# A change to a kernel

A Trainium2 kernel in raw Bass. Each change is traced through the code before it is run; then its result is given, and at the end why.

## The inputs

From the reference program:

~~~python
kernel_name = 'mk_early_fusion_d1_tok_img768_r4_c4f79b'
~~~

The reference program's inputs, by name, type and shape:

~~~text
x: float32 [4, 3, 96, 96]
txt: float32 [4, 512, 192]
L0_tok_curve: int32 [256, 2]
L0_tok_proj_w: float32 [192, 3]
L0_tok_proj_b: float32 [192]
L0_attn_Wq: float32 [192, 768]
L0_attn_Wk: float32 [192, 768]
L0_attn_Wv: float32 [192, 384]
L0_attn_Wg: float32 [192, 384]
L0_attn_Wo: float32 [384, 192]
L0_attn_gn_weight: float32 [384]
L0_attn_gn_bias: float32 [384]
L0_ffn_P: float32 [8, 192, 16]
L0_ffn_C: float32 [8, 64, 16]
L0_ffn_W1: float32 [8, 64, 16, 32]
L0_ffn_b1: float32 [8, 64, 32]
L0_ffn_W2: float32 [8, 64, 32, 16]
L0_ffn_b2: float32 [8, 64, 16]
L0_ffn_G1: float32 [128, 64]
L0_ffn_g1b: float32 [64]
L0_ffn_G2: float32 [64, 192]
L0_ffn_g2b: float32 [192]
~~~

## The kernel

This version passes the check below. Parts that the changes do not touch are left out, as marked.

~~~python
from contextlib import ExitStack
import concourse.bass as bass
from concourse import mybir
F32 = mybir.dt.float32
BF16 = mybir.dt.bfloat16
I32 = mybir.dt.int32
ALU = mybir.AluOpType
ACT = mybir.ActivationFunctionType
AXX = mybir.AxisListType.X
P = 128
B, CIN, IMG = 4, 3, 96
NPATCH, TXT, D = 256, 512, 192
D2 = D - P
T = NPATCH + TXT
CH = T // P
TILES = B * CH
PAIRS = TILES // 2
H, DQK, DV = 6, 128, 64
QK = H * DQK
HV = H * DV
VP = HV // P
S, R, M, TOPK, HID, GH = 8, 16, 64, 4, 32, 64
BLK = 512
NBLK = B * T // BLK
NIT = NBLK * 4
# ... lines 26 to 31 stand in the diff
def ds(start, size):
    return bass.ds(start, size)
def fused_layer(nc, t):
    out = t["out"]
    w1_parts = nc.dram_tensor("w1_parts", (3, P, M * HID), BF16, kind="Internal").ap()
    b1_parts = nc.dram_tensor("b1_parts", (3, P, P), BF16, kind="Internal").ap()
    z_parts = nc.dram_tensor("z_parts", (3, P, B * T), BF16, kind="Internal").ap()
    w_parts = nc.dram_tensor("w_parts", (3, S * M, B * T), BF16, kind="Internal").ap()
    with ExitStack() as ctx:
        def alloc(stack, name, shape, dt=F32):
            return stack.enter_context(nc.sbuf_tensor(name, shape, dt))
        def sb(name, shape, dt=F32):
            return alloc(ctx, name, shape, dt)
        def sem(name):
            return ctx.enter_context(nc.semaphore(name))
        h = sb("h", [P, TILES + 2, D])
        ident = sb("ident", [P, P])
        stats = sb("stats", [P, TILES + 2, 6])
        mean = sb("mean", [P, TILES + 2])
        rstd = sb("rstd", [P, TILES + 2])
        gns = sb("gns", [P, TILES, VP, 6])
        lns = sb("lns", [P, 4, TILES + 2])
        with ExitStack() as region:
# ... lines 55 to 61 stand in the diff
            sc = alloc(region, "sc", [P, S, M + 4])
            mr = alloc(region, "mr", [P, S, M + 4])
            dist = alloc(region, "dist", [P, S * M + S * TOPK])
            taken = alloc(region, "taken", [P, S, M])
            wn = alloc(region, "wn", [P, S, M])
        gap = ctx.enter_context(nc.sbuf_tensor("region_one", [P, 2 * TILES * VP * P], F32))
        with ExitStack() as region:
# ... lines 69 to 74 left out
            t2 = alloc(region, "t2", [P, 4, H, DQK])
            qkT = alloc(region, "qkT", [P, 4, H, P])
            pT = alloc(region, "pT", [P, 2, H, P])
            vn = alloc(region, "vn", [P, 2, H, DV])
            state = alloc(region, "state", [P, 2, H, DV])
# ... lines 80 to 86 stand in the diff
            iota_p = alloc(region, "iota_p", [P, 1])
            iota_x = alloc(region, "iota_x", [P, IMG])
            row_hot = alloc(region, "row_hot", [IMG, NPATCH])
            col_hot = alloc(region, "col_hot", [P, 2, IMG])
# ... lines 91 to 93 left out
        w1st = sb("w1st", [P, S, M * HID], BF16)
        zT = sb("zT", [P, B * T])
        w2cur = sb("w2cur", [P, 8, 4, 32])
        b2w = sb("b2w", [P, 4, P])
        sel = sb("sel", [96, 8, P], BF16)
        cblk = sb("cblk", [P, S * M])
        pw = sb("pw", [P, 2, P])
        g1 = sb("g1", [P, 2, GH])
        g1b = sb("g1b", [GH, 1])
        g2 = sb("g2", [GH + 1, D])
        uT = sb("uT", [GH + 1, BLK])
        wo = sb("wo", [P, VP, D])
        gnw = sb("gnw", [P, VP])
        gnb = sb("gnb", [P, VP])
        halves = sb("halves", [P, P])
        gmv = sb("gmv", [P, B, VP, 2])
# ... lines 110 to 116 stand in the diff
        top8 = sb("top8", [P, S, 8])
        top4 = sb("top4", [P, S, TOPK])
        norm = sb("norm", [P, 2, S])
# ... lines 120 to 133 stand in the diff
            return ps[p0:p1, n * 512 + a:n * 512 + b]
        block = ctx.enter_context(nc.Block())
        names = ("ld_img ld_text ld_attn ld_late ld_w1 ld_scr st_w1 st_z zero hot seen picked_s pix_t pixt_s img image "
                 "st1 ln_var ln_std ln_done xn_d xn_t xn_e "
                 "q0 q1 k0 k1 v0 v1 g0 g1s rq0 rq1 rk0 rk1 ve0 ve1 ge0 ge1 aq0 aq1 ak0 ak1 tq0 tq1 tk0 tk1 "
                 "eq0 eq1 ek0 ek1 sc0 sc1 m0 m1 st0s st1s o0 o1 oe0 oe1 se0 se1 reset dchain "
                 "gn_in gn_m gn_dev gn_v gn_std gn_done yn yg_d wo_s res "
# ... lines 141 to 150 stand in the diff
        def settle(eng):
            eng.wait_ge(s["ready"], 1)
        @block.sync
        def _(sp):
            sp.dma_start(curve_bc[:, :, :], _bcast(t["curve"], IMG)).then_inc(s["ld_img"], 16)
# ... lines 156 to 161 left out
            sp.dma_start(ident[:, :], t["ident"]).then_inc(s["ld_img"], 16)
            for b in range(B):
# ... lines 164 to 188 stand in the diff
                             w1_parts[k].rearrange("(s r) n -> r s n", r=R)).then_inc(s["ld_scr"], 16)
# ... lines 190 to 200 stand in the diff
                    sp.dma_start(w_parts[k, :, ds(tile * P, P)].rearrange("(g p) n -> p g n", p=P),
                                 wp[:, k, :, :]).then_inc(s["w_stored"], 16)
            def load_stack(i, par, blk, a, kt):
                for n, k in enumerate((0, 0, 1, 0, 2, 1)):
                    sp.dma_start(zst[R * n:R * n + R, ds(par, 1), :, :].rearrange("p o j n -> p (o j) n"),
                                 z_parts[k, ds(a * (4 * R), 4 * R), ds(blk * BLK, BLK)]
                                 .rearrange("(j r) n -> r j n", r=R)).then_inc(s["stack"], 16)
                for k in range(3):
                    sp.dma_start(wst[32 * k:32 * k + 32, ds(par, 1), :, :].rearrange("p o j n -> p (o j) n"),
                                 _gate_rows(w_parts, k, a, kt, blk)).then_inc(s["stack"], 16)
            def load_w2(i, combo, half):
# ... lines 212 to 240 stand in the diff
                    sp.wait_ge(s["fin_h"], LENT + blk + 1)
                    for x in range(2):
                        sp.dma_start(out[ds(bb * 2 + x, 1), ds(cb * 2 * P, 2 * P), :]
                                     .rearrange("o (k p) e -> p (o k) e", p=P),
                                     h[:, ds(blk * 4 + x, 3), :][:, 0:3:2, :]).then_inc(s["stored"], 16)
            sp.wait_ge(s["stored"], 16 * 2 * NBLK)
        @block.tensor
        def _(pe):
            pe.wait_ge(s["ld_img"], 16 * 7)
            pe.wait_ge(s["hot"], 1)
            for n in range(2):
                for k in range(3):
                    mm = pe.matmul(bank(3 * n + k, 0, 384), row_hot[:, n * P:n * P + P],
# ... lines 254 to 256 left out
            for n in range(2):
                mm = pe.transpose(bank(6, n * P, n * P + P, 0, B * CIN + 1), pix[:, n, :], ident[:, :])
            mm.then_inc(s["pix_t"], 1)
            pe.wait_ge(s["pixt_s"], 1)
            for n in range(2):
                for k in range(2):
                    mm = pe.matmul(bank(2 * n + k, 0, 384), pixT[:, n, :], wblk[:, 384 * k:384 * k + 384],
                                   start=True, stop=True)
            mm.then_inc(s["img"], 1)
            def xn_turn(n):
                pe.wait_ge(s["xn_d"], n + 1)
                for x in range(2):
                    pe.transpose(bank(4, x * P, x * P + P), xn[:, x, 0:P], ident[:, :])
                    mm = pe.transpose(bank(4, (2 + x) * P, (3 + x) * P, 0, D2), xn[:, x, P:D], ident[:, :])
# ... lines 271 to 274 left out
            def wide(to, x, col, n, name):
                for a in range(0, n, 512):
# ... lines 277 to 279 left out
                    mm = pe.matmul(bank(to + a // 512, 0, w), xnT[0:D2, x, 1, :], wcat[0:D2, 1, col + a:col + a + w],
                                   start=False, stop=True)
                mm.then_inc(s[name], 1)
            def values_gates(to, x):
                wide(to, x, 2 * QK, HV, f"v{x}")
                for g in range(VP):
                    col = 2 * QK + HV + g * P
# ... lines 287 to 360 left out
            pe.matmul(bank(0, 0, 24), halves[:, :], gmv[:, :, :, :].rearrange("p b g k -> p (b g k)"),
                      start=True, stop=True).then_inc(s["gn_m"], 1)
# ... lines 363 to 384 stand in the diff
                pe.wait_ge(s["y_begun"], LENT + tile)
                pe.wait_ge(s["zc"], tile + 1)
                pe.matmul(bank(7), zcur[:, :], cblk[:, :], start=True, stop=True).then_inc(s["s_full"], 1)
            def turn_gates(tile):
                pe.wait_ge(s["p_w"], LENT + tile + 1)
                for g in range(4):
                    mm = pe.transpose(bank(7, g * P, g * P + P),
                                      wn[:, 2 * g:2 * g + 2, :].rearrange("p s m -> p (s m)"), ident[:, :])
# ... lines 393 to 459 stand in the diff
                    mm = pe.matmul(bank(0, 0, 512, 0, GH), g1[:, a, :], ysum[:, ds(i * 2 + a + 1, 1), :]
                                   .rearrange("p o n -> p (o n)"), start=(a == 0), stop=(a == 1))
                mm.then_inc(s["fin_u"], 1)
                pe.wait_ge(s["fin_g"], i + 1)
                pe.wait_ge(s["fin_h"], LENT + i)
                for n in range(4):
                    mm = pe.matmul(bank(1 + n, 0, D), uT[:, n * P:n * P + P], g2[:, :], start=True, stop=True)
# ... lines 467 to 472 stand in the diff
            for n in range(2):
                for k in range(2):
# ... lines 475 to 480 stand in the diff
                act.wait_ge(s["xn_t"], LENT + n + 1)
                act.copy(xnT[:, :, 0, :], bank(4, 0, 2 * P).rearrange("p (x n) -> p x n", x=2))
# ... lines 483 to 488 stand in the diff
                    for x in range(2):
                        act.wait_ge(s["g0" if x == 0 else "g1s"], k + 1)
                        act.activation(gate[:, ds(k * 2 + x, 1), :, :].rearrange("p o g n -> p (o g n)"),
                                       bank(5 + 2 * x, 0, 384), ACT.Silu).then_inc(s[f"ge{x}"], 1)
                    xn_out(k + 1)
                    for x, kind in ((0, 1), (1, 0), (0, 0), (1, 1)):
                        what = "qk"[kind]
                        act.wait_ge(s[f"t{what}{x}"], k + 1)
                        act.wait_ge(s[f"o{x}"], LENT + k)
# ... lines 498 to 540 stand in the diff
                act.wait_ge(s["p_taken"], LENT + tile)
                act.wait_ge(s["p_dist"], LENT + tile)
                act.copy(sc[:, :, 0:M], bank(7).rearrange("p (s m) -> p s m", m=M)).then_inc(s["s_copied"], 1)
            def exps(tile):
                act.wait_ge(s["p_dist"], LENT + tile + 1)
                act.activation(dist[:, :], dist[:, :], ACT.Exp).then_inc(s["e_done"], 1)
            def high_part(tile):
                act.wait_ge(s["t_full"], LENT + tile + 1)
                act.wait_ge(s["w_stored"], LENT + 48 * tile)
                act.copy(wp[:, 0, :, :].rearrange("p g n -> p (g n)"), bank(7)).then_inc(s["hi_done"], 1)
                act.wait_ge(s["b2_full"], LENT + tile)
                act.copy(wT[:, :, :].rearrange("p g n -> p (g n)"), bank(7)).then_inc(s["wT_done"], 1)
            def begin_sums(tile, blk, col):
# ... lines 554 to 572 stand in the diff
                        exps(i + LEAD)
                    if prep and n == 6:
# ... lines 575 to 581 stand in the diff
            with act.Fori(NIT - LEAD, NIT) as i:
                iteration(i, False)
            with act.Fori(0, NBLK) as i:
                act.wait_ge(s["fin_u"], i + 1)
                act.wait_ge(s["fin_o"], LENT + i)
# ... lines 587 to 589 left out
        def _(dve):
            links = [0]
            def link(ins):
                links[0] += 1
                ins.then_inc(s["dchain"], 1)
                dve.wait_ge(s["dchain"], links[0])
            dve.memset(h[:, TILES:TILES + 2, :], 0.0)
            dve.memset(stats[:, TILES:TILES + 2, :], 0.0)
            link(dve.memset(pix[:, :, :], 1.0))
            dve.wait_ge(s["ld_img"], 16 * 7)
            dve.tensor_scalar(row_hot[:, :], curve_bc[:, :, 1], iota_p[0:IMG, 0:1], None, ALU.is_equal).then_inc(s["hot"], 1)
            link(dve.tensor_copy(curve_f[:, :, :], curve_n[:, :, :]))
# ... lines 602 to 607 stand in the diff
                                       ps[:, 3 * n * 512:(3 * n + 3) * 512].rearrange("p (k f) -> p k f", k=3)[:, :, 0:384]
                                       .rearrange("p k (b x) -> p k b x", x=IMG),
                                       _mid2(col_hot[:, n, :], 3, 4), ALU.mult))
                ins = dve.tensor_reduce(pix[:, n, 0:B * CIN], picked.rearrange("p (n x) -> p n x", x=IMG), AXX, ALU.add)
# ... lines 612 to 614 left out
            def moments(n, extra):
# ... lines 616 to 619 left out
                link(dve.tensor_tensor(lns[:, 0, :], lns[:, 1, :], lns[:, 1, :], ALU.mult))
                link(dve.tensor_tensor(lns[:, 1, :], st[:, :, 2], st[:, :, 5], ALU.add))
                link(dve.tensor_scalar(lns[:, 1, :], lns[:, 1, :], 1.0 / D, EPS, ALU.mult, ALU.add))
                dve.scalar_tensor_tensor(lns[:, 2, :], lns[:, 0, :], 0.25, lns[:, 1, :], ALU.mult,
# ... lines 624 to 629 stand in the diff
                dve.bn_stats(stats[:, ds(i, 1), :].rearrange("p o k -> p (o k)"),
                             h[:, ds(i, 1), :].rearrange("p o e -> p (o e)")).then_inc(s["st1"], 1)
            dve.wait_ge(s["st1"], TILES)
            moments(1, 0)
            def xn_make(n):
                dve.wait_ge(s["xn_t"], LENT + n)
                for x in range(2):
                    ins = dve.tensor_scalar(xn[:, x, :], h[:, ds(n * 2 + x, 1), :].rearrange("p o e -> p (o e)"),
# ... lines 638 to 645 left out
            def rotate(x, kind, k, c):
# ... lines 647 to 656 left out
                dve.tensor_tensor(t2[:, n, :, hd:], src[:, :, 0:hd], table(c, 2 * kind + 1, hd, DQK),
                                  ALU.mult).then_inc(s[f"r{what}{x}"], 1)
            def values(x, k, c):
                dve.wait_ge(s[f"v{x}"], k + 1)
# ... lines 661 to 666 stand in the diff
                dve.wait_ge(s["se1"], LENT + bb * CH)
                dve.memset(state[:, :, :, :], 0.0).then_inc(s["reset"], 1)
                with dve.Fori(0, CH) as c:
# ... lines 670 to 692 left out
                    for x in range(2):
                        dve.wait_ge(s[f"oe{x}"], LENT + k + 1)
                        for g in range(VP):
                            ins = dve.bn_stats(gns[:, ds(k * 2 + x, 1), g, :].rearrange("p o k -> p (o k)"),
                                               oT[:, ds(k * 2 + x, 1), g, :].rearrange("p o n -> p (o n)"))
                    ins.then_inc(s["st1"], 1)
            dve.wait_ge(s["st1"], TILES + PAIRS)
            attention_over(dve)
            for b in range(B):
                first = 12 * (b // 2) + b % 2
# ... lines 703 to 711 stand in the diff
            dve.tensor_tensor(gtmp[:, 1, :, :], gtmp[:, 0, :, :], gtmp[:, 0, :, :], ALU.mult).then_inc(s["gn_dev"], 1)
            link(dve.tensor_scalar(gtmp[:, 4, :, :], m1[:, :, :, 1], EPS, None, ALU.add))
            link(dve.tensor_copy(gtmp[:, 5, :, :], m1[:, :, :, 0]))
# ... lines 715 to 765 stand in the diff
                dve.tensor_copy(zcur[:, :], zT[:, ds(tile * P, P)]).then_inc(s["zc"], 1)
            def carry_waits():
                dve.memset(carrier[:, :], 0.0)
            def search(tile):
                dve.wait_ge(s["s_copied"], tile + 1)
                dve.wait_ge(s["p_dist"], LENT + tile)
                dve.wait_ge(s["p_taken"], LENT + tile)
                carry_waits()
                for g in range(S):
                    ins = dve.max(top8[:, g, :], sc[:, g, 0:M])
# ... lines 776 to 782 left out
                for g in range(S):
                    ins = dve.match_replace(mr[:, g, :], top8[:, g, :], sc[:, g, :], TAKEN)
                ins.then_inc(s["t_mr"], 1)
            def normaliser(tile):
                dve.wait_ge(s["e_done"], tile + 1)
                dve.wait_ge(s["p_w"], LENT + tile)
                dve.tensor_reduce(norm[:, 0, :], dist[:, S * M:].rearrange("p (s k) -> p s k", k=TOPK), AXX,
                                  ALU.add).then_inc(s["n_done"], 1)
                dve.wait_ge(s["n_done"], LENT + tile * 3 + 1)
# ... lines 792 to 810 stand in the diff
                dve.wait_ge(s["y_begun"], LENT + begun)
                v = ysum[:, slot, :].rearrange("p o n -> p (o n)")
                dve.tensor_tensor(v, bank(6), v, ALU.add).then_inc(s["y_kept"], 1)
            def iteration(i, prep):
                for n in range(8):
                    for j in range(4):
# ... lines 817 to 834 stand in the diff
            with dve.Fori(NIT - LEAD, NIT) as i:
                iteration(i, False)
            keep_sums(NIT, slice(12, 13), TILES)
            dve.wait_ge(s["y_kept"], LENT + NIT + 1)
            dve.memset(carrier[:, :], 0.0).then_inc(s["fin_y"], NBLK)
# ... lines 840 to 843 left out
                dve.tensor_tensor(v, src, v, ALU.add).then_inc(s["fin_h"], 1)
        @block.gpsimd
        def _(pool):
# ... lines 847 to 857 left out
            def gates(tile):
                pool.wait_ge(s["p_em"], LENT + tile)
                pool.wait_ge(s["n_done"], LENT + tile * 3)
# ... lines 861 to 866 left out
                pool.wait_ge(s["t_mr"], LENT + tile + 1)
                pool.tensor_tensor(taken[:, :, :], sc[:, :, 0:M], mr[:, :, 0:M], ALU.subtract).then_inc(s["p_taken"], 1)
                pool.wait_ge(s["p_taken"], LENT + tile + 1)
                pool.wait_ge(s["e_done"], tile + 1)
                pool.wait_ge(s["t_full"], LENT + tile)
                pool.tensor_tensor(taken[:, :, :], dist[:, 0:S * M].rearrange("p (s m) -> p s m", m=M),
                                   taken[:, :, :], ALU.mult).then_inc(s["p_em"], 1)
# ... lines 874 to 879 stand in the diff
                pool.wait_ge(s["mid_done"], tile + 1)
                pool.tensor_tensor(wp[:, 2, :, :], wr[:, :, :], wp[:, 1, :, :], ALU.subtract).then_inc(s["lo_done"], 1)
            pool.wait_ge(s["ready"], 1)
# ... lines 883 to 895 left out
def constants():
# ... lines 897 to 913 left out
    sel = np.zeros((3, 32, 8, 4, HID))
# ... lines 915 to 930 left out
    cblk = np.zeros((S, R, S, M), f)
# ... lines 932 to 935 left out
    b2 = np.zeros((2, M, 4, 4, 32), f)
    for k in range(S):
        b2[k % 2, :, k // 2, k % 4, 0:R] = g["L0_ffn_b2"][k]
    g1 = np.zeros((4, 32, 2, GH), f)
# ... lines 940 to 964 left out
~~~

## The check

Each version is built for the chip and then run in the instruction-level simulator with its race detector on. The run must end, and the outputs must be finite and agree with the reference within bounds. A version can fail by a data race, a semaphore race, a deadlock, NaN or inf, wrong values, a read of memory that it has not written, or a refusal by the build. The simulator fills memory that was never written with NaN and refuses most reads of bytes that still belong to an earlier tile.

## Change 1, to the kernel above

~~~diff
--- before.py
+++ after.py
@@ -26,6 +26,8 @@
 LEAD = 5
 LENT = 1
 UNITS = 32
+RING = 16
+AHEAD = 6
 TAKEN = -2.0 ** 100
 FILLER = -2.0 ** 101
 EPS = 1e-5
@@ -55,7 +57,6 @@
             oT = alloc(region, "oT", [P, TILES, VP, P])
             gate = alloc(region, "gate", [P, TILES, VP, P])
         with ExitStack() as region:
-            ring = alloc(region, "ring", [P, 8, BLK])
             ysum = alloc(region, "ysum", [P, 13, BLK])
             zst = alloc(region, "zst", [P, 2, 4, BLK], BF16)
             wst = alloc(region, "wst", [P, 2, 4, BLK], BF16)
@@ -80,7 +81,11 @@
             xn = alloc(region, "xn", [P, 2, D])
             xnT = alloc(region, "xnT", [P, 2, 2, P])
             xim = t1[0:IMG, 0:2, :, :].rearrange("p a h d -> p (a h d)")[:, 0:B * CIN * IMG]
-            picked = t2[:, 0:2, :, :].rearrange("p a h d -> p (a h d)")[:, 0:B * CIN * IMG]
+            picked = pT[:, :, :, :].rearrange("p a h d -> p (a h d)")[:, 0:B * CIN * IMG]
+            w1f = t2[:, :, :, :].rearrange("p a h d -> p (a h d)")[:, 0:M * HID]
+            w1p = qkT[:, :, :, :].rearrange("p a h d -> p (a h d)").bitcast(BF16).rearrange("p (k n) -> p k n", k=3)
+            b1f = vn[:, 0, 0:2, :].rearrange("p a h -> p (a h)")
+            b1p = vn[:, 1, :, :].rearrange("p a h -> p (a h)").bitcast(BF16)[:, 0:3 * P].rearrange("p (k n) -> p k n", k=3)
             curve_bc = alloc(region, "curve_bc", [IMG, NPATCH, 2], I32)
             curve_n = alloc(region, "curve_n", [P, 2, 2], I32)
             curve_f = alloc(region, "curve_f", [P, 2, 2])
@@ -110,7 +115,7 @@
         gtmp = sb("gtmp", [P, 6, B, VP])
         gscale = sb("gscale", [P, B, VP])
         gbias = sb("gbias", [P, B, VP])
-        yg = sb("yg", [P, 2, VP, P])
+        yg = sb("yg", [P, 4, VP, P])
         zcur = sb("zcur", [P, P])
         carrier = sb("carrier", [P, 1])
         act_carrier = sb("act_carrier", [P, 1])
@@ -120,14 +125,12 @@
         wp = sb("wp", [P, 3, 4, P], BF16)
         wr = sb("wr", [P, 4, P])
         wT = sb("wT", [P, 4, P])
-        w1f = sb("w1f", [P, M * HID])
-        w1p = sb("w1p", [P, 3, M * HID], BF16)
-        b1f = sb("b1f", [P, P])
-        b1p = sb("b1p", [P, 3, P], BF16)
-        zp = sb("zp", [P, 3, BLK], BF16)
-        zr = sb("zr", [P, BLK])
-        x2 = sb("x2", [P, 4, D])
-        x2T = sb("x2T", [P, 2, BLK])
+        with ExitStack() as region:
+            zp = alloc(region, "zp", [P, 3, BLK], BF16)
+            zr = alloc(region, "zr", [P, BLK])
+            x2 = alloc(region, "x2", [P, 4, D])
+            x2T = alloc(region, "x2T", [P, 2, BLK])
+        ring = sb("ring", [P, RING, BLK])
         del gap
         ps = ctx.enter_context(nc.psum_tensor("ps", [P, 8 * 512], F32))
         def bank(n, a=0, b=512, p0=0, p1=P):
@@ -141,10 +144,10 @@
                  "x2_d x2_t x2_e z_s z_hi z_r z_mid z_lo b_hi b_r b_mid "
                  "a_full a_free w_full w_free w2_done y_done y_kept zc s_full s_copied t_top t_mr p_dist p_taken e_done "
                  "n_done p_em p_w t_full hi_done r_done mid_done lo_done w_stored stack w2_lo w2_hi wT_done b2_full y_begun sel_cast "
-                 "ready fin_y fin_u fin_g fin_o fin_h stored").split()
+                 "ready cleared w1_lo fin_y fin_u fin_g fin_o fin_h stored").split()
         s = {n: sem(n) for n in names}
         lent = ("oe0 se0 oe1 se1 m0 m1 o0 o1 aq0 aq1 ak0 ak1 x2_e x2_t z_s res wo_s y_begun "
-                "t_mr p_dist p_taken b2_full w_stored st_z fin_o fin_h s_full p_w lo_done t_full p_em n_done w2_done y_kept w_full xn_t").split()
+                "t_mr p_dist p_taken b2_full w_stored st_z fin_o fin_h s_full p_w lo_done t_full p_em n_done w2_done y_kept w_full xn_t z_r z_lo").split()
         def attention_over(eng):
             for n in ("oe0", "oe1", "se0", "se1", "ge0", "ge1", "xn_e"):
                 eng.wait_ge(s[n], PAIRS + (n == "xn_e") + LENT * (n in lent))
@@ -164,25 +167,25 @@
                 first = 12 * (b // 2) + 4 + b % 2
                 sp.dma_start(h[:, first:first + 7:2, :],
                              t["txt"][b].rearrange("(c p) e -> p c e", p=P)).then_inc(s["ld_text"], 16)
+            sp.dma_start(w1f, t["w1"]).then_inc(s["ld_w1"], 16)
+            sp.dma_start(b1f, t["b1"]).then_inc(s["ld_w1"], 16)
             sp.dma_start(wcat[:, 0, :], t["wcat"][0:P, :]).then_inc(s["ld_attn"], 16)
             sp.dma_start(wcat[0:D2, 1, :], t["wcat"][P:D, :]).then_inc(s["ld_attn"], 16)
             sp.dma_start(rope[:, :, :, :], t["rope"]).then_inc(s["ld_attn"], 16)
             sp.dma_start(oscale[:, :, :, :], t["oscale"]).then_inc(s["ld_attn"], 16)
             sp.dma_start(vscale[:, :, :], t["vscale"]).then_inc(s["ld_attn"], 16)
             sp.dma_start(causal[:, :], t["causal"]).then_inc(s["ld_attn"], 16)
+            sp.wait_ge(s["w1_lo"], 1)
+            for k in range(3):
+                sp.dma_start(w1_parts[k], w1p[:, k, :]).then_inc(s["st_w1"], 16)
+                sp.dma_start(b1_parts[k], b1p[:, k, :]).then_inc(s["st_w1"], 16)
             attention_over(sp)
-            sp.dma_start(w1f[:, :], t["w1"]).then_inc(s["ld_w1"], 16)
-            sp.dma_start(b1f[:, :], t["b1"]).then_inc(s["ld_w1"], 16)
             for dst, src in ((halves[:, :], t["halves"]), (gnw[:, :], t["gnw"]), (gnb[:, :], t["gnb"]),
                              (wo[:, :, :], t["wo"].rearrange("(c p) e -> p c e", p=P)),
                              (pw[:, 0, :], t["pw"][0:P, :]), (pw[0:D2, 1, :], t["pw"][P:D, :]),
-                             (cblk[:, :], t["cblk"]), (b2w[:, :, :], t["b2"]), (x2T[0:96, :, :], t["sel"]), (g1[:, :, :], t["g1"]),
-                             (g1b[:, :], t["g1b"]), (g2[:, :], t["g2"])):
+                             (cblk[:, :], t["cblk"]), (b2w[:, :, :], t["b2"]), (x2T[0:96, :, :], t["sel"]),
+                             (g1[:, :, :], t["g1"]), (g1b[:, :], t["g1b"]), (g2[:, :], t["g2"])):
                 sp.dma_start(dst, src).then_inc(s["ld_late"], 16)
-            sp.wait_ge(s["z_lo"], 1)
-            for k in range(3):
-                sp.dma_start(w1_parts[k], w1p[:, k, :]).then_inc(s["st_w1"], 16)
-                sp.dma_start(b1_parts[k], b1p[:, k, :]).then_inc(s["st_w1"], 16)
             sp.wait_ge(s["st_w1"], 96)
             for n, k in enumerate((0, 1, 0, 2, 0, 1)):
                 sp.dma_start(w1st[R * n:R * n + R, :, :],
@@ -190,11 +193,10 @@
             for k in range(3):
                 sp.dma_start(w1st[96 + k:97 + k, :, :],
                              b1_parts[k].rearrange("(o s a) n -> o s (a n)", o=1, s=S)).then_inc(s["ld_scr"], 16)
-            with sp.Fori(0, NBLK) as i:
-                sp.wait_ge(s["z_lo"], i + 2)
+            def store_z(i):
+                sp.wait_ge(s["z_lo"], LENT + i + 1)
                 sp.dma_start(z_parts[:, :, ds(i * BLK, BLK)].rearrange("k p n -> p k n"),
                              zp[:, :, :]).then_inc(s["st_z"], 16)
-            sp.wait_ge(s["st_z"], LENT + 16 * NBLK)
             def store_gates(tile):
                 sp.wait_ge(s["lo_done"], LENT + tile + 1)
                 for k in range(3):
@@ -212,29 +214,32 @@
                 sp.dma_start(w2cur[:, 4 * half:4 * half + 4, :, :].rearrange("p q j r -> p (q j r)"),
                              t["w2"][ds(combo, 1), :, 512 * half:512 * half + 512]
                              .rearrange("o p n -> (o p) n")).then_inc(s["w2_hi" if half else "w2_lo"], 16)
+            store_z(0)
             with sp.Fori(0, LEAD) as i:
+                store_z(i + 1)
                 store_gates(i)
+            sp.wait_ge(s["st_z"], LENT + 16 * NBLK)
             sp.wait_ge(s["w_stored"], LENT + 48 * LEAD)
-            sp.wait_ge(s["ready"], 1)
+            sp.wait_ge(s["cleared"], 1)
             load_stack(0, 0, 0, 0, 0)
             load_w2(0, 0, 0)
-            def step(i, last=False, gates=True):
+            def step(i, gates):
                 sp.wait_ge(s["w2_done"], LENT + 8 * i + 1)
                 load_w2(i, i % 4, 1)
-                if not last:
-                    sp.wait_ge(s["w_full"], LENT + UNITS * i)
-                    sp.wait_ge(s["stack"], 144 * (i + 1))
-                    sp.wait_ge(s["w_stored"], LENT + (48 * (i + LEAD) if gates else 48 * TILES))
-                    n = i + 1
-                    load_stack(n, n % 2, n // 4, (n // 2) % 2, n % 2)
-                    sp.wait_ge(s["w2_done"], LENT + 8 * i + 5)
-                    load_w2(n, n % 4, 0)
+                sp.wait_ge(s["w_full"], LENT + UNITS * i)
+                sp.wait_ge(s["stack"], 144 * (i + 1))
+                sp.wait_ge(s["w_stored"], LENT + gates)
+                n = (i + 1) % NIT
+                load_stack(n, n % 2, n // 4, (n // 2) % 2, n % 2)
+                sp.wait_ge(s["w2_done"], LENT + 8 * i + 5)
+                load_w2(n, n % 4, 0)
             with sp.Fori(0, NIT - LEAD) as i:
-                step(i)
+                step(i, 48 * (i + LEAD))
                 store_gates(i + LEAD)
-            with sp.Fori(NIT - LEAD, NIT - 1) as i:
-                step(i, gates=False)
-            step(NIT - 1, last=True)
+            with sp.Fori(NIT - LEAD, NIT) as i:
+                step(i, 48 * TILES)
+            sp.wait_ge(s["stack"], 144 * (NIT + 1))
+            sp.wait_ge(s["w2_lo"], 16 * (NIT + 1))
             with sp.Fori(0, 2) as bb:
                 with sp.Fori(0, 3) as cb:
                     blk = bb * 3 + cb
@@ -363,22 +368,23 @@
             pe.wait_ge(s["gn_dev"], 1)
             pe.matmul(bank(1, 0, 12), halves[:, :], gtmp[:, 1, :, :].rearrange("p b g -> p (b g)"),
                       start=True, stop=True).then_inc(s["gn_v"], 1)
-            with pe.Fori(0, PAIRS) as k:
-                for x in range(2):
-                    pe.wait_ge(s["yg_d"], k * 2 + x + 1)
-                    pe.wait_ge(s["res"], LENT + k * 2)
+            with pe.Fori(0, NBLK) as k:
+                for x in range(4):
+                    pe.wait_ge(s["yg_d"], k * 4 + x + 1)
+                    pe.wait_ge(s["res"], LENT + k * 4)
                     for g in range(VP):
                         mm = pe.matmul(bank(2 + x, 0, D), yg[:, x, g, :], wo[:, g, :], start=(g == 0), stop=(g == VP - 1))
                     mm.then_inc(s["wo_s"], 1)
-            with pe.Fori(0, NBLK) as i:
+            def turn_x2(i):
                 pe.wait_ge(s["x2_d"], i + 1)
                 pe.wait_ge(s["x2_e"], LENT + i)
                 for n in range(4):
                     pe.transpose(bank(4, n * P, n * P + P), x2[:, n, 0:P], ident[:, :])
                     mm = pe.transpose(bank(5, n * P, n * P + P, 0, D2), x2[:, n, P:D], ident[:, :])
                 mm.then_inc(s["x2_t"], 1)
+            def project_z(i):
                 pe.wait_ge(s["x2_e"], LENT + i + 1)
-                pe.wait_ge(s["z_r"], i + 1)
+                pe.wait_ge(s["z_r"], LENT + i)
                 pe.matmul(bank(6), pw[:, 0, :], x2T[:, 0, :], start=True, stop=False)
                 pe.matmul(bank(6), pw[0:D2, 1, :], x2T[0:D2, 1, :], start=False, stop=True).then_inc(s["z_s"], 1)
             def scores(tile):
@@ -393,67 +399,76 @@
                 mm.then_inc(s["t_full"], 1)
             def gated_b2(tile):
                 pe.wait_ge(s["wT_done"], tile + 1)
-                pe.wait_ge(s["r_done"], tile + 1)
                 for a in range(2):
                     for g in range(2):
                         mm = pe.matmul(bank(7, a * P, a * P + P), b2w[:, 2 * a + g, :], wT[:, 2 * a + g, :],
                                        start=(g == 0), stop=(g == 1))
                 mm.then_inc(s["b2_full"], 1)
-            pe.wait_ge(s["z_r"], NBLK + 1)
+            turn_x2(0)
+            project_z(0)
             with pe.Fori(0, LEAD) as i:
+                turn_x2(i + 1)
                 scores(i)
+                project_z(i + 1)
                 turn_gates(i)
                 gated_b2(i)
-            pe.wait_ge(s["ready"], 1)
+            pe.wait_ge(s["cleared"], 1)
+            pe.wait_ge(s["z_r"], LENT + NBLK)
             pe.wait_ge(s["sel_cast"], 1)
-            pe.matmul(bank(6), sel[0:96, 0, :], zst[0:96, 1, 0, :], start=True, stop=True)
+            pe.matmul(bank(6), ring[:, RING - 1, 0:P], ring[:, RING - 1, :], start=True, stop=True)
             pe.wait_ge(s["ld_scr"], 16 * 9)
-            def second(n, i, u0, wait):
+            w1flat = w1st[:, :, :].rearrange("p s n -> p (s n)")
+            zflat = zst[:, :, :, :].rearrange("p a j n -> p (a j n)")
+            wflat = wst[:, :, :, :].rearrange("p a j n -> p (a j n)")
+            def first(i, u):
+                m = i + 1 if u >= UNITS else i
+                v = u % UNITS
+                n, j = v // 4, v % 4
+                if v == 0:
+                    pe.wait_ge(s["stack"], 144 * (m + 1))
+                pe.wait_ge(s["a_free"], UNITS * i + u + 1)
+                base = ((m // 2) % 2) * (4 * M * HID) + (m % 2) * (32 * HID)
+                pe.matmul(bank(v % 4), w1flat[0:99, ds(base + (j * (M * HID) + n * P), P)],
+                          zflat[0:99, ds((m % 2) * (4 * BLK) + j * BLK, BLK)],
+                          start=True, stop=True).then_inc(s["a_full"], 1)
+            def second(n, wait):
                 pe.wait_ge(s["w_free"], wait + 2)
                 for j in range(4):
-                    mm = pe.matmul(bank(6, 0, 512, 32 * j, 32 * j + 32), w2cur[:, n, j, :], ring[:, (4 * n + j) % 8, :],
+                    mm = pe.matmul(bank(6, 0, 512, 32 * j, 32 * j + 32), w2cur[:, n, j, :], ring[:, (4 * n + j) % RING, :],
                                    start=(n == 0), stop=(n == 7), skip_group_check=True)
                 mm.then_inc(s["w2_done"], 1)
                 return mm
             def iteration(i, prep):
-                par = i % 2
-                a = (i // 2) % 2
-                base = a * (4 * M * HID) + par * (32 * HID)
-                pe.wait_ge(s["stack"], 144 * (i + 1))
-                w1flat = w1st[:, :, :].rearrange("p s n -> p (s n)")
-                zflat = zst[:, :, :, :].rearrange("p a j n -> p (a j n)")
-                wflat = wst[:, :, :, :].rearrange("p a j n -> p (a j n)")
                 for n in range(8):
                     for j in range(4):
                         u = 4 * n + j
-                        pe.wait_ge(s["a_free"], UNITS * i + u + 1)
-                        pe.matmul(bank(u % 4), w1flat[0:99, ds(base + j * (M * HID) + n * P, P)],
-                                  zflat[0:99, ds(par * (4 * BLK) + j * BLK, BLK)],
-                                  start=True, stop=True).then_inc(s["a_full"], 1)
                         pe.wait_ge(s["w_free"], UNITS * i + u + 1)
                         pe.matmul(bank(4 + u % 2), sel[:, n, :],
-                                  wflat[0:96, ds(par * (4 * BLK) + j * BLK, BLK)],
+                                  wflat[0:96, ds((i % 2) * (4 * BLK) + j * BLK, BLK)],
                                   start=True, stop=True).then_inc(s["w_full"], 1)
+                        first(i, u + AHEAD)
                     if n == 0:
-                        second(7, i, 28, UNITS * i)
+                        second(7, UNITS * i)
                     else:
                         if n == 1:
                             pe.wait_ge(s["y_kept"], LENT + i + 1)
                             pe.wait_ge(s["w2_lo"], 16 * (i + 1))
                         if n == 5:
                             pe.wait_ge(s["w2_hi"], 16 * (i + 1))
-                        second(n - 1, i, 4 * (n - 1), UNITS * i + 4 * n)
-                    if prep and n == 1:
+                        second(n - 1, UNITS * i + 4 * n)
+                    if prep and n == 0:
                         scores(i + LEAD)
+                    if prep and n == 5:
+                        turn_gates(i + LEAD)
                     if prep and n == 6:
-                        turn_gates(i + LEAD)
-                    if prep and n == 7:
                         gated_b2(i + LEAD)
+            for u in range(AHEAD):
+                first(0, u)
             with pe.Fori(0, NIT - LEAD) as i:
                 iteration(i, True)
             with pe.Fori(NIT - LEAD, NIT) as i:
                 iteration(i, False)
-            second(7, NIT, 28, UNITS * NIT)
+            second(7, UNITS * NIT)
             with pe.Fori(0, NBLK) as i:
                 pe.wait_ge(s["fin_y"], i + 1)
                 for a in range(2):
@@ -467,6 +482,9 @@
                 mm.then_inc(s["fin_o"], 1)
         @block.scalar
         def _(act):
+            act.wait_ge(s["ld_w1"], 32)
+            act.copy(w1p[:, 0, :], w1f)
+            act.copy(b1p[:, 0, :], b1f).then_inc(s["b_hi"], 1)
             act.wait_ge(s["pix_t"], 1)
             act.copy(pixT[:, :, :], bank(6, 0, 2 * P, 0, B * CIN + 1).rearrange("p (n t) -> p n t", n=2)).then_inc(s["pixt_s"], 1)
             act.wait_ge(s["img"], 1)
@@ -475,6 +493,9 @@
                     mm = act.copy(h[:, 12 * k + 2 * n:12 * k + 2 * n + 2, :],
                                   bank(2 * n + k, 0, 384).rearrange("p (b e) -> p b e", b=2))
             mm.then_inc(s["image"], 1)
+            act.wait_ge(s["b_r"], 1)
+            act.copy(w1p[:, 1, :], w1f)
+            act.copy(b1p[:, 1, :], b1f).then_inc(s["b_mid"], 1)
             act.wait_ge(s["ln_var"], 1)
             act.activation(lns[:, 3, :], lns[:, 2, :], ACT.Sqrt).then_inc(s["ln_std"], 1)
             def xn_out(n):
@@ -483,6 +504,7 @@
                 act.copy(xnT[0:D2, :, 1, :], bank(4, 2 * P, 4 * P, 0, D2)
                          .rearrange("p (x n) -> p x n", x=2)).then_inc(s["xn_e"], 1)
             xn_out(0)
+            act.wait_ge(s["st_w1"], 96)
             with act.Fori(0, 2) as bb:
                 with act.Fori(0, CH) as c:
                     k = bb * CH + c
@@ -498,43 +520,39 @@
                         to = (0 if x else 4) + 2 * kind
                         act.copy(qkT[:, 2 * x + kind, :, :].rearrange("p h n -> p (h n)"),
                                  ps[:, to * 512:to * 512 + QK]).then_inc(s[f"e{what}{x}"], 1)
-            act.wait_ge(s["ld_w1"], 32)
-            act.copy(w1p[:, 0, :], w1f[:, :])
-            act.copy(b1p[:, 0, :], b1f[:, :]).then_inc(s["b_hi"], 1)
-            act.wait_ge(s["b_r"], 1)
-            act.copy(w1p[:, 1, :], w1f[:, :])
-            act.copy(b1p[:, 1, :], b1f[:, :]).then_inc(s["b_mid"], 1)
             act.wait_ge(s["gn_std"], 1)
             act.activation(gtmp[:, 3, :, :], gtmp[:, 2, :, :], ACT.Sqrt).then_inc(s["gn_std"], 1)
             act.wait_ge(s["ld_late"], 16 * 12)
             act.copy(sel[:, :, :].rearrange("p q n -> p (q n)"), x2T[0:96, :, :].rearrange("p a n -> p (a n)")).then_inc(s["sel_cast"], 1)
             act.wait_ge(s["gn_done"], 1)
             with act.Fori(0, 2) as bb:
-                with act.Fori(0, CH) as c:
-                    k = bb * CH + c
-                    for x in range(2):
-                        act.wait_ge(s["wo_s"], LENT + k * 2)
+                with act.Fori(0, CH // 2) as cb:
+                    k = bb * (CH // 2) + cb
+                    for x in range(4):
+                        act.wait_ge(s["wo_s"], LENT + k * 4)
                         for g in range(VP):
-                            col = (bb * 2 + x) * VP + g
+                            col = (bb * 2 + x % 2) * VP + g
                             mm = act.activation(yg[:, x, g, :],
-                                                oT[:, ds(k * 2 + x, 1), g, :].rearrange("p o n -> p (o n)"),
+                                                oT[:, ds(k * 4 + x, 1), g, :].rearrange("p o n -> p (o n)"),
                                                 ACT.Identity,
                                                 bias=gbias[:, :, :].rearrange("p b g -> p (b g)")[:, ds(col, 1)],
                                                 scale=gscale[:, :, :].rearrange("p b g -> p (b g)")[:, ds(col, 1)])
                         mm.then_inc(s["yn"], 1)
             act.wait_ge(s["ln_var"], 2)
             act.activation(lns[:, 3, :], lns[:, 2, :], ACT.Sqrt).then_inc(s["ln_std"], 1)
-            with act.Fori(0, NBLK) as i:
+            act.wait_ge(s["sel_cast"], 1)
+            def x2_out(i):
                 act.wait_ge(s["x2_t"], LENT + i + 1)
-                act.wait_ge(s["sel_cast"], 1)
                 act.wait_ge(s["z_s"], LENT + i)
                 act.copy(x2T[:, 0, :], bank(4))
                 act.copy(x2T[0:D2, 1, :], bank(5, 0, 512, 0, D2)).then_inc(s["x2_e"], 1)
+            def z_out(i):
                 act.wait_ge(s["z_s"], LENT + i + 1)
                 act.wait_ge(s["st_z"], LENT + 16 * i)
                 act.copy(zT[:, ds(i * BLK, BLK)], bank(6))
                 act.copy(zp[:, 0, :], bank(6)).then_inc(s["z_hi"], 1)
-                act.wait_ge(s["z_r"], i + 2)
+            def z_mid(i):
+                act.wait_ge(s["z_r"], LENT + i + 1)
                 act.copy(zp[:, 1, :], zr[:, :]).then_inc(s["z_mid"], 1)
             def copy_scores(tile):
                 act.wait_ge(s["s_full"], LENT + tile + 1)
@@ -554,19 +572,24 @@
                 act.wait_ge(s["b2_full"], LENT + tile + 1)
                 act.copy(ysum[:, ds(blk * 2 + 1, 2), ds(col, P)],
                          bank(7, 0, 2 * P).rearrange("p (a n) -> p a n", a=2)).then_inc(s["y_begun"], 1)
+            x2_out(0)
+            z_out(0)
+            z_mid(0)
             act.wait_ge(s["ready"], 1)
             with act.Fori(0, LEAD) as i:
+                x2_out(i + 1)
                 copy_scores(i)
+                z_out(i + 1)
                 exps(i)
+                z_mid(i + 1)
                 high_part(i)
                 begin_sums(i, i // 4, (i % 4) * P)
             def iteration(i, prep):
                 for n in range(8):
-                    act.wait_ge(s["w2_done"], LENT + 8 * i + n)
                     for j in range(4):
                         u = 4 * n + j
                         act.wait_ge(s["a_full"], UNITS * i + u + 1)
-                        act.activation(ring[:, u % 8, :], bank(u % 4), ACT.Gelu_apprx_tanh).then_inc(s["a_free"], 1)
+                        act.activation(ring[:, u % RING, :], bank(u % 4), ACT.Gelu_apprx_tanh).then_inc(s["a_free"], 1)
                     if prep and n == 1:
                         copy_scores(i + LEAD)
                     if prep and n == 4:
@@ -575,7 +598,7 @@
                         high_part(i + LEAD)
                     if prep and n == 7:
                         begin_sums(i + LEAD, (i + LEAD) // 4, ((i + LEAD) % 4) * P)
-            act.wait_ge(s["ready"], 1)
+            act.wait_ge(s["cleared"], 1)
             act.copy(act_carrier[:, :], ident[:, 0:1]).then_inc(s["a_free"], 4)
             with act.Fori(0, NIT - LEAD) as i:
                 iteration(i, True)
@@ -602,6 +625,9 @@
             for n in range(2):
                 ins = dve.tensor_scalar(col_hot[:, n, :], iota_x[:, :], curve_f[:, n, 0:1], None, ALU.is_equal)
             link(ins)
+            dve.wait_ge(s["b_hi"], 1)
+            dve.tensor_tensor(w1f, w1f, w1p[:, 0, :], ALU.subtract)
+            dve.tensor_tensor(b1f, b1f, b1p[:, 0, :], ALU.subtract).then_inc(s["b_r"], 1)
             dve.wait_ge(s["seen"], 1)
             for n in range(2):
                 link(dve.tensor_tensor(picked.rearrange("p (k b x) -> p k b x", k=3, x=IMG),
@@ -624,6 +650,10 @@
                                          ALU.add).then_inc(s["ln_var"], 1)
                 dve.wait_ge(s["ln_std"], n)
                 link(dve.reciprocal(rstd[:, :], lns[:, 3, :]))
+            dve.wait_ge(s["b_mid"], 1)
+            dve.wait_ge(s["b_r"], 1)
+            dve.tensor_tensor(w1p[:, 2, :], w1f, w1p[:, 1, :], ALU.subtract)
+            dve.tensor_tensor(b1p[:, 2, :], b1f, b1p[:, 1, :], ALU.subtract).then_inc(s["w1_lo"], 1)
             dve.wait_ge(s["image"], 1)
             dve.wait_ge(s["ld_text"], 64)
             with dve.Fori(0, TILES) as i:
@@ -661,6 +691,8 @@
                 dve.tensor_tensor(vn[:, x, :, :], bank(4 + 2 * x, 0, HV).rearrange("p (h v) -> p h v", v=DV),
                                   _last(vscale[:, ds(c, 1), :].rearrange("p o h -> p (o h)"), DV),
                                   ALU.mult).then_inc(s[f"ve{x}"], 1)
+            dve.wait_ge(s["w1_lo"], 1)
+            dve.wait_ge(s["st_w1"], 96)
             with dve.Fori(0, 2) as bb:
                 dve.wait_ge(s["o0"], LENT + bb * CH)
                 dve.wait_ge(s["o1"], LENT + bb * CH)
@@ -703,9 +735,6 @@
                 for g in range(VP):
                     ins = dve.bn_aggr(gmv[:, b, g, :], gns[:, first:first + 11:2, g, :])
             ins.then_inc(s["gn_in"], 1)
-            dve.wait_ge(s["b_hi"], 1)
-            dve.tensor_tensor(w1f[:, :], w1f[:, :], w1p[:, 0, :], ALU.subtract)
-            dve.tensor_tensor(b1f[:, :], b1f[:, :], b1p[:, 0, :], ALU.subtract).then_inc(s["b_r"], 1)
             dve.wait_ge(s["gn_m"], 1)
             m1 = bank(0, 0, 24).rearrange("p (b g k) -> p b g k", b=B, g=VP)
             link(dve.tensor_tensor(gtmp[:, 0, :, :], gmv[:, :, :, 0], m1[:, :, :, 0], ALU.subtract))
@@ -715,51 +744,50 @@
             dve.wait_ge(s["gn_v"], 1)
             dve.tensor_tensor(gtmp[:, 2, :, :], bank(1, 0, 12).rearrange("p (b g) -> p b g", b=B), gtmp[:, 4, :, :],
                               ALU.add).then_inc(s["gn_std"], 1)
-            dve.wait_ge(s["b_mid"], 1)
-            dve.tensor_tensor(w1p[:, 2, :], w1f[:, :], w1p[:, 1, :], ALU.subtract)
-            dve.tensor_tensor(b1p[:, 2, :], b1f[:, :], b1p[:, 1, :], ALU.subtract).then_inc(s["z_lo"], 1)
             dve.wait_ge(s["gn_std"], 2)
             dve.wait_ge(s["ld_late"], 16 * 12)
             link(dve.reciprocal(gtmp[:, 0, :, :], gtmp[:, 3, :, :]))
             link(dve.tensor_tensor(gscale[:, :, :], gtmp[:, 0, :, :], _mid(gnw[:, :], B), ALU.mult))
             link(dve.tensor_tensor(gtmp[:, 4, :, :], gtmp[:, 5, :, :], gscale[:, :, :], ALU.mult))
             dve.tensor_tensor(gbias[:, :, :], _mid(gnb[:, :], B), gtmp[:, 4, :, :], ALU.subtract).then_inc(s["gn_done"], 1)
-            with dve.Fori(0, PAIRS) as k:
-                for x in range(2):
-                    dve.wait_ge(s["yn"], k * 2 + x + 1)
+            with dve.Fori(0, NBLK) as k:
+                for x in range(4):
+                    dve.wait_ge(s["yn"], k * 4 + x + 1)
                     v = yg[:, x, :, :].rearrange("p g n -> p (g n)")
-                    dve.tensor_tensor(v, v, gate[:, ds(k * 2 + x, 1), :, :].rearrange("p o g n -> p (o g n)"),
+                    dve.tensor_tensor(v, v, gate[:, ds(k * 4 + x, 1), :, :].rearrange("p o g n -> p (o g n)"),
                                       ALU.mult).then_inc(s["yg_d"], 1)
-                for x in range(2):
-                    hx = h[:, ds(k * 2 + x, 1), :].rearrange("p o e -> p (o e)")
-                    dve.wait_ge(s["wo_s"], LENT + k * 2 + x + 1)
+                for x in range(4):
+                    dve.wait_ge(s["wo_s"], LENT + k * 4 + x + 1)
+                    hx = h[:, ds(k * 4 + x, 1), :].rearrange("p o e -> p (o e)")
                     dve.tensor_tensor(hx, bank(2 + x, 0, D), hx, ALU.add).then_inc(s["res"], 1)
-                    dve.wait_ge(s["res"], LENT + k * 2 + x + 1)
-                    dve.bn_stats(stats[:, ds(k * 2 + x, 1), :].rearrange("p o k -> p (o k)"), hx).then_inc(s["st1"], 1)
-            dve.wait_ge(s["st1"], TILES + PAIRS + TILES)
+                dve.wait_ge(s["res"], LENT + k * 4 + 4)
+                for x in range(4):
+                    ins = dve.bn_stats(stats[:, ds(k * 4 + x, 1), :].rearrange("p o k -> p (o k)"),
+                                       h[:, ds(k * 4 + x, 1), :].rearrange("p o e -> p (o e)"))
+                ins.then_inc(s["st1"], 1)
+            dve.wait_ge(s["st1"], TILES + PAIRS + NBLK)
             dve.wait_ge(s["dchain"], links[0])
             moments(2, 0)
             dve.wait_ge(s["yg_d"], TILES)
-            dve.memset(ring[:, :, :], 0.0)
-            dve.memset(ysum[:, :, :], 0.0)
-            dve.memset(zst[:, :, :, :], 0.0)
-            dve.memset(wst[:, :, :, :], 0.0)
-            dve.memset(w2cur[:, :, :, :], 0.0)
+            dve.memset(ysum[:, 0, :], 0.0)
+            dve.memset(zst[96:99, :, :, :], 1.0)
+            dve.memset(w2cur[:, 7, :, :], 0.0)
             dve.memset(uT[:, :], 1.0)
-            link(dve.memset(norm[:, :, :], 0.0))
-            link(dve.memset(zst[96:99, :, :, :], 1.0))
-            dve.memset(sc[:, :, M:M + 4], FILLER).then_inc(s["z_r"], 1)
-            with dve.Fori(0, NBLK) as i:
+            dve.memset(sc[:, :, M:M + 4], FILLER).then_inc(s["ready"], 1)
+            def x2_make(i):
                 dve.wait_ge(s["x2_t"], LENT + i)
                 for n in range(4):
                     ins = dve.tensor_scalar(x2[:, n, :], h[:, ds(i * 4 + n, 1), :].rearrange("p o e -> p (o e)"),
                                             mean[:, ds(i * 4 + n, 1)], rstd[:, ds(i * 4 + n, 1)],
                                             ALU.subtract, ALU.mult)
                 ins.then_inc(s["x2_d"], 1)
+            def z_rest(i):
                 dve.wait_ge(s["z_hi"], i + 1)
+                dve.wait_ge(s["z_lo"], LENT + i)
                 dve.tensor_tensor(zr[:, :], bank(6), zp[:, 0, :], ALU.subtract).then_inc(s["z_r"], 1)
+            def z_low(i):
                 dve.wait_ge(s["z_mid"], i + 1)
-                dve.wait_ge(s["z_r"], i + 2)
+                dve.wait_ge(s["z_r"], LENT + i + 1)
                 dve.tensor_tensor(zp[:, 2, :], zr[:, :], zp[:, 1, :], ALU.subtract).then_inc(s["z_lo"], 1)
             def place_z(tile):
                 dve.wait_ge(s["s_full"], LENT + tile)
@@ -792,19 +820,19 @@
                 dve.tensor_scalar(norm[:, 0, :], norm[:, 0, :], -TAKEN, None, ALU.mult).then_inc(s["n_done"], 1)
                 dve.wait_ge(s["n_done"], LENT + tile * 3 + 2)
                 dve.reciprocal(norm[:, 1, :], norm[:, 0, :]).then_inc(s["n_done"], 1)
-            def remainder(tile):
-                dve.wait_ge(s["wT_done"], tile + 1)
-                dve.wait_ge(s["lo_done"], LENT + tile)
-                dve.tensor_tensor(wr[:, :, :].rearrange("p g n -> p (g n)"), bank(7),
-                                  wp[:, 0, :, :].rearrange("p g n -> p (g n)"), ALU.subtract).then_inc(s["r_done"], 1)
-            dve.wait_ge(s["z_r"], NBLK + 1)
-            dve.memset(carrier[:, :], 0.0).then_inc(s["ready"], 1)
+            x2_make(0)
+            z_rest(0)
+            z_low(0)
             dve.wait_ge(s["ready"], 1)
             with dve.Fori(0, LEAD) as i:
+                x2_make(i + 1)
                 place_z(i)
+                z_rest(i + 1)
                 search(i)
+                z_low(i + 1)
                 normaliser(i)
-                remainder(i)
+            dve.wait_ge(s["st_z"], LENT + 16 * NBLK)
+            dve.memset(ring[:, RING - 4:RING, :], 0.0).then_inc(s["cleared"], 1)
             def keep_sums(i, slot, begun):
                 dve.wait_ge(s["w2_done"], LENT + 8 * i + 1)
                 dve.wait_ge(s["y_kept"], LENT + i)
@@ -817,18 +845,16 @@
                         u = 4 * n + j
                         dve.wait_ge(s["a_free"], UNITS * i + u + 1 + 4)
                         dve.wait_ge(s["w_full"], LENT + UNITS * i + u + 1)
-                        dve.tensor_tensor(ring[:, u % 8, :], bank(4 + u % 2), ring[:, u % 8, :],
+                        dve.tensor_tensor(ring[:, u % RING, :], bank(4 + u % 2), ring[:, u % RING, :],
                                           ALU.mult).then_inc(s["w_free"], 1)
+                        if prep and u == 0:
+                            place_z(i + LEAD)
                     if n == 0:
-                        if prep:
-                            place_z(i + LEAD)
                         keep_sums(i, ds((i + 1) // 2, 1), i + LEAD - 1 if prep else TILES)
                     if prep and n == 2:
                         search(i + LEAD)
-                    if prep and n == 5:
+                    if prep and n == 4:
                         normaliser(i + LEAD)
-                    if prep and n == 6:
-                        remainder(i + LEAD)
             dve.memset(carrier[:, :], 0.0).then_inc(s["w_free"], 2)
             with dve.Fori(0, NIT - LEAD) as i:
                 iteration(i, True)
@@ -874,6 +900,8 @@
                 pool.wait_ge(s["p_em"], LENT + tile + 1)
                 pool.wait_ge(s["n_done"], LENT + tile * 3 + 3)
                 pool.tensor_tensor(wn[:, :, :], taken[:, :, :], _last(norm[:, 1, :], M), ALU.mult).then_inc(s["p_w"], 1)
+                pool.wait_ge(s["wT_done"], tile + 1)
+                pool.tensor_tensor(wr[:, :, :], wT[:, :, :], wp[:, 0, :, :], ALU.subtract).then_inc(s["r_done"], 1)
                 settle(pool)
                 pool.wait_ge(s["r_done"], tile + 1)
                 pool.tensor_copy(wp[:, 1, :, :], wr[:, :, :]).then_inc(s["mid_done"], 1)
~~~

### Trace

1. Hunks in order.
- Constants: RING = 16, AHEAD = 6.
- SBUF: `ring` leaves the first region. `picked` moves to pT. `w1f`, `w1p`, `b1f`, `b1p` become views of t2, qkT, vn. `yg` goes to 4 slots. zp, zr, x2, x2T go into a closed region, and `ring` [P,16,512] is allocated after it.
- Semaphores: `cleared` and `w1_lo` are new; z_r and z_lo become lent.
- SP: w1/b1 loads and stores move early, `store_z` joins the lead loop, `step` always loads a next stack modulo NIT, and two final waits appear.
- PE: the wo loop covers four tiles (banks 2-5). x2/z work joins the lead loop. `first` runs six units ahead. `gated_b2` loses its r_done wait. The prep blocks move.
- ACT: early w1 split, four-tile yg loop, x2/z helpers, and no w2_done wait before `ring`.
- DVE: early split, four-tile residual, fewer memsets, `ring[12:16]` cleared, `remainder` removed.
- Pool: computes `wr` from wT.

2. Early split. The w1f view takes 2048 of t2's 4*6*128 = 3072 floats. w1p is 6144 bf16 = 3*2048 over qkT. b1p takes 384 of 768 bf16 in vn[:,1], and b1f takes 128 floats in vn[:,0]. Writers: SP fills w1f and b1f (ld_w1 32), ACT writes part 0 (b_hi), DVE subtracts (b_r), ACT writes part 1 (b_mid), and DVE waits b_mid and b_r and writes part 2 (w1_lo). Can attention overwrite these before the stores have read them? ACT has `act.wait_ge(s["st_w1"], 96)` before its qkT copies, and DVE waits the same 96 before t2 and vn writes. Six stores times 16 is 96. Closed.

3. Space, in bytes. The permanent head (h, ident, stats, mean, rstd, gns, lns) is 23456 and `region_one` is 73728. The late tensors from w1st through wT, with yg at 6144, are 77252. `ring` is 32768 and covers the 12288 of zp, zr, x2, x2T. The total is 207204 against about 208 KiB. That leaves about 5,600 before small padding, so it fits.

4. Four-tile loop. For k=0, PE waits yg_d 1..4 and res LENT. For k=5 it waits yg_d 21..24 and res LENT+20. The batch column `bb * 2 + x % 2` matches tile 4k+x, where even and odd tiles are the two batches. st1 ends at 24+12+6 = 42, the count that DVE waits. Bank 4 is reused by `turn_x2(0)` only after x2_d, which DVE issues after all res reads.

5. Lead loop. Does the z work deadlock with the gates? At i=0, DVE makes x2 block 1, places z 0, and waits z_hi 2. ACT reaches `z_out(1)` after `copy_scores(0)`, which needs `scores(0)`, which needs only zc 1. `project_z(1)` needs x2_e LENT+2 and z_r LENT+1, both already issued. `z_low(1)` needs z_mid 2, which follows `exps(0)`, which follows the search already issued. At i=4 the last block is 5, and st_z ends at LENT+96. No cycle. z_r and z_lo are now lent, and all their waits add LENT. The lines that raise the lent names are left out.

6. Aliasing of `ring` with zp, zr, x2, x2T (slots 0-5). ACT first writes slot 0 after `cleared`, which DVE raises after `st_z` LENT+96 and its own zr reads. ACT already waited z_s for PE's x2T reads. Closed by `cleared`.

7. Removed memsets. The priming `second(7, 0)` reads ring slots 12..15, cleared by `dve.memset(ring[:, RING - 4:RING, :], 0.0)`, and w2cur[:,7], cleared too. ysum slot 0 is cleared, and slots 1..12 are filled by `begin_sums`. zst rows 0..95 come from six 16-row DMAs and rows 96..98 from the memset; matmuls read 0:99 only.

8. Ring without the w2_done wait. ACT writes unit 4g+16 over unit 4g. `second(g)` is issued after position 4g+7, whose `first` is unit 4g+13. So `first` of unit 4g+14 and later follows `second(g)`. The Trainium skill's TensorE page says MATMULs start and end in program order, so a_full for unit 4g+16 implies that `second(g)` has read its slots. Closed.

9. Pool `wr`. Pool waits wT_done tile+1, and both of ACT's bank 7 copies precede it. Can ACT overwrite wT too early? The next t_full needs the next p_w, which pool issues after waiting r_done. wr reuse is covered because `high_part` waits w_stored 48*tile, which requires lo_done. With no DVE read of bank 7, wT_done suffices for `gated_b2`.

10. Middle trip, i=10. `first(10, 32)` at position 26 waits stack 144*12. SP loads stack 11 in `step(10)` after w2_done LENT+81, early in the trip. It also waits a_free 320+33, meaning unit 28. ACT reaches unit 28 after `high_part`, whose t_full came from `turn_gates` after position 23. No cycle.

11. Last trip, i=23. Does run-ahead get its a_free counts? The waiting line is `pe.wait_ge(s["a_free"], UNITS * i + u + 1)`, called as `first(i, u + AHEAD)` without a guard.
- Position 29: argument 35, wait 736+36 = 772.
- Position 30: argument 36, wait 773.
- Position 31: argument 37, wait 774.

The increments are `then_inc(s["a_free"], 4)` once and one per activation, 24*32 = 768. The total is 772. SP's extra stack (144*25) feeds the run-ahead operands, but no extra a_free exists. After its loop ACT goes to `act.wait_ge(s["fin_u"], i + 1)`, which PE raises only later. a_free is not in `lent`. PE therefore stops at position 30 with 772 against 773.

12. Consequences. Unit 30 of the last trip has its w_full issued before that wait, but unit 31's w_full is never issued, so DVE stops on it. `second(6)`, `second(7)` and fin_u never come. SP needs w2_done only up to LENT+8*23+5, then waits on fin_h, which never comes. All four engines wait for ever. The left-out ACT lines 587 to 589 sit behind that fin_u wait, so they cannot release PE.

13. Weighing. Allocation, aliasing, ring reuse and the lead loop close. The one fault is the run-ahead past the final unit: it needs a_free 773 and 774 where 772 is the maximum. It occurs on every schedule, and no race was found before it. The forecast is a hang near the end of the main loop.

Verdict before the run: it deadlocks (chance of passing: 4 in 100).

### Result

The version deadlocked.

~~~text
DeadlockException: Deadlock detected!
simulate(): machine quiescent with 6 timeline(s) still parked — deadlock:
  The program has branches, so an instruction said to be still to come may never run.
  Core 0: PE is stuck at I-3948 (FusedRegOps, just before kernel.py:431): a_free (Sem187) is 772 and must be >= 773. Everything found on this core that adds to it has run; ACT I-2607 (Activation, kernel.py:592) is the last in program order.
  Core 0: SP is stuck at I-3867 (FusedRegOps, just before kernel.py:248): fin_h (Sem224) is 1 and must be >= 2. DVE I-3701 (TensorTensor, kernel.py:870) would add 1, but comes 11 instructions after I-3684, where DVE is stuck.
  Core 0: DVE is stuck at I-3684 (TensorTensor, kernel.py:848): w_full (Sem188) is 768 and must be >= 769. PE I-1404 (Matmult, kernel.py:446) adds 1 on each pass of its loop, and PE is stuck in that loop at I-3948; 31 more instructions would add to it.
  Core 0: ACT is stuck at I-2618 (EventSemaphore, just before kernel.py:610): fin_u (Sem221) is 0 and must be >= 1. PE I-1953 (Matmult, kernel.py:475) would add 1, but comes 22 instructions after I-3948, where PE is stuck.
  Core 0: PL is stuck at I-3825 (EventSemaphore): barrier_Pool_Activation_PE_DVE_SP_gather (Sem96) is 0 and must be >= 4. SP I-3822 (Drain) would add 1, but comes 11 instructions after I-3867, where SP is stuck; 3 more instructions would add to it.
~~~

## Trying a fix

Step 11 found this fault. PE's park at a_free 772 against 773 is `first(23, 36)` at position 30, and position 31 would need 774. DVE's w_full 768, ACT's fin_u 0 and SP's fin_h 1 follow from it, as step 12 says; the Pool barrier waits behind SP.

~~~diff
--- before.py
+++ after.py
@@ -605,4 +605,5 @@
             with act.Fori(NIT - LEAD, NIT) as i:
                 iteration(i, False)
+            act.copy(act_carrier[:, :], ident[:, 0:1]).then_inc(s["a_free"], AHEAD - 4)
             with act.Fori(0, NBLK) as i:
                 act.wait_ge(s["fin_u"], i + 1)
~~~

After its 768 activations ACT adds AHEAD - 4 = 2, so a_free ends at 774, just what position 31 needs. Units 4 and 5 of the run-ahead overwrite banks 0 and 1, whose run-ahead results nobody reads, and PE's final matmuls follow in order. DVE's highest wait, 772, is met before the new increment, which ACT issues later. The second write to `act_carrier` has no reader. The untested final section remains the main risk. Chance of passing: 88 in 100.

The patched version passed the check.

The passing run confirms that a_free reaches 774 and that no second fault lay behind the wait, the final section included; the patched version was not run on a chip. The patch cures the fault, with no wait added, and keeps the uniform last trip. The six run-ahead products stay, computed and read by no activation, together with SP's extra loads. No other printed place needs mending.

## Why change 1 failed

The deciding counts come from the code: a wait for a count above the sum of all its increments never ends. Before the change PE asked in each trip only for its own units, so PE's highest wait on `a_free` was 736 + 32 = 768, below the total of 772 with the priming 4. A chip would hang too (not run), because the Trainium skill's page on debugging hangs lists unsatisfiable semaphore waits as a cause of kernel hangs.

The trace in hindsight. Steps 11 and 12 decided it and hold. The runs settle step 3's doubt about space, since the build produced a program, and step 5's question about the lead loop, since PE reached its last trip. Step 5 leaned on left-out lines for how the lent names are raised. Step 3 summed only the late phase; the attention region's left-out allocations were not counted. The trace named no second fault, and the patched version passed without showing one.

To carry over. When one engine is made to run ahead of another inside a loop, work out the highest count its waits ask for on the last trip and compare it with the sum of all increments, priming ones included.
